# A change to a kernel

A Trainium2 kernel in raw Bass. Each change is traced through the code before it is run; then its result is given, and at the end why.

## The inputs

From the reference program:

~~~python
kernel_name = 'mk_macaron_d2_jaxref_r8_5f0de3'
~~~

The reference program's inputs, by name, type and shape:

~~~text
L0_attn_tokens: float32 [4, 512, 128]
L0_attn_norm_w: float32 [128]
L0_attn_Wq: float32 [128, 1024]
L0_attn_Wkv: float32 [128, 2048]
L0_attn_Wout: float32 [1024, 128]
L0_attn_Wg: float32 [128, 16]
L0_ffn_W1: float32 [512, 128]
L0_ffn_b1: float32 [512]
L0_ffn_W2: float32 [128, 512]
L0_ffn_b2: float32 [128]
L1_attn_ln_gamma: float32 [128]
L1_attn_ln_beta: float32 [128]
L1_attn_w_qkv: float32 [3072, 128]
L1_attn_w_out: float32 [128, 1024]
L1_attn_b_out: float32 [128]
L1_ffn_Wg: float32 [128, 8]
L1_ffn_bg: float32 [8]
L1_ffn_W1: float32 [8, 128, 512]
L1_ffn_W2: float32 [8, 512, 128]
L1_ffn_W3: float32 [8, 128, 512]
~~~

## The kernel

This version passes the check below. Parts that the changes do not touch are left out, as marked.

~~~python
import math
from contextlib import ExitStack
import concourse.bass as bass
from concourse import mybir
from concourse.bass import ds
F32 = mybir.dt.float32
F16 = mybir.dt.float16
BF16 = mybir.dt.bfloat16
I32 = mybir.dt.int32
U32 = mybir.dt.uint32
ALU = mybir.AluOpType
ACT = mybir.ActivationFunctionType
AX = mybir.AxisListType
PHASES = ("ffn", "attn0", "ffn", "moe", "attn1", "moe")
def macaron_block(nc: bass.Bass, ins, out, phases):
    tokens = ins["L0_attn_tokens"]
    NB, SEQ, D = tokens.shape
    P = 128
    TOK = NB * SEQ
    NT = TOK // P
    TPB = SEQ // P
    CH = 512
    NCH = TOK // CH
    TPC = CH // P
    INNER = ins["L0_attn_Wq"].shape[1]
    HEADS = ins["L0_attn_Wg"].shape[1]
    DH = INNER // HEADS
    PAIRS = HEADS // 2
    ITEMS = NB * PAIRS
    DFF = ins["L0_ffn_W1"].shape[0]
    FB = DFF // P
    EXPERTS, _, H = ins["L1_ffn_W1"].shape
    HB = H // P
    TOPK = 2
    ETILES = (TOPK * TOK + EXPERTS * (P - 1)) // P
    W_UP = 64.0
    LN_EPS = 1e-5
    RMS_EPS = 2.0 ** -23
    Q_UP = W_UP * DH ** -0.5
    EXP_LIFT = 4.0
    NEG = -1e30
    assert (P, CH, 2 * DH, TPC, TPB, HB) == (128, 512, 128, 4, 4, 4) and D == P
    ctx = ExitStack()
    with ctx:
        def sb(name, shape, dt):
            return ctx.enter_context(nc.sbuf_tensor(name, shape, dt))
        def sem(name):
            return ctx.enter_context(nc.semaphore(name))
        X = sb("X", [P, NT, D], F32)
        XN = sb("XN", [P, NT, D], F32)
        XTh = sb("XTh", [P, TOK], F16)
        XTl = sb("XTl", [P, TOK], F16)
        T32 = sb("T32", [P, CH], F32)
        ident = sb("ident", [P, P], F32)
        identh = sb("identh", [P, P], F16)
        identb = sb("identb", [P, P], BF16)
        mask_qk = sb("mask_qk", [P, CH], F32)
# ... lines 58 to 61 left out
        before = sb("before", [P, P], F16)
# ... lines 63 to 89 left out
        gates = sb("gates", [P, NT, HEADS], F32)
        E1h = sb("E1h", [P, EXPERTS, H], F16)
        E1l = sb("E1l", [P, EXPERTS, H], F16)
        E3h = sb("E3h", [P, EXPERTS, H], F16)
# ... lines 94 to 109 left out
        ARENA = 22320
        GRING = 3
        XRING = 4
        YRING = 4
# ... lines 114 to 137 left out
        RING = 4
        QKh = carve([RING, 2, CH], F16)
        QKl = carve([RING, 2, CH], F16)
        VH = carve([RING, TPB, 2, DH + 2], F16)
        VL = carve([RING, TPB, 2, DH], F16)
        PCOLS = 1280
        P32 = carve([2, PCOLS], F32)
        PH = carve([2, 2, PCOLS], F16)
        PL = carve([2, 2, PCOLS], F16)
        NM = carve([2, CH], F16)
        MX = carve([TPB, 2, DH], F16)
# ... lines 149 to 153 left out
        MX_DONE = (0, 2, 6, 8)
# ... lines 155 to 169 left out
        XG = carve([XRING, D], F32)
# ... lines 171 to 185 left out
        SA = carve([2, H], F32)
        G32 = carve([2, H], F32)
        GH = carve([GRING, HB, P], F16)
        GL = carve([GRING, HB, P], F16)
        YS = carve([YRING, D], F32)
        ps = ctx.enter_context(nc.psum_tensor("ps", [P, 8, CH], F32))
        x_rows = nc.dram_tensor("x_rows", (TOK, D), F32).ap()
        y_rows = nc.dram_tensor("y_rows", (TOPK * TOK + ETILES * P, D), F32).ap()
# ... lines 194 to 220 left out
        s_ln_tp = sem("ln_tp")
        s_ln_hi = sem("ln_hi")
# ... lines 223 to 287 left out
        def moved(m, slot, t):
            return 16 * (m * ((ETILES + XRING - 1 - slot) // XRING) + (t + XRING - 1 - slot) // XRING)
        def stepper(eng, chain):
            n = [0]
            def step(ins):
                n[0] += 1
                ins.then_inc(chain, 1)
                eng.wait_ge(chain, n[0])
            return step
# ... lines 297 to 302 left out
        def staged(i):
            return stage[:, i // 2, (i % 2) * INNER:(i % 2 + 1) * INNER]
# ... lines 305 to 308 left out
        experts = []
        for w, h, l in (("L1_ffn_W1", E1h, E1l), ("L1_ffn_W3", E3h, E3l)):
            for e in range(0, EXPERTS, 4):
                experts.append((ins[w][e:e + 4].rearrange("e p h -> p e h"), h[:, e:e + 4, :], l[:, e:e + 4, :]))
# ... lines 313 to 316 left out
        def quarter(q):
            i, e = q // 4, q % 4
            return stage[:, i % 2, e * H:(e + 1) * H], experts[i][1][:, e], experts[i][2][:, e]
        NORM_ORDER = ((0, 0), (0, 1), (0, 2), (0, 3), (1, 0), (1, 1), (1, 2), (1, 3), (2, 0), (3, 0), (2, 1), (3, 1),
                      (2, 2), (3, 2), (2, 3), (3, 3), (4, 0), (4, 1), (4, 2), (4, 3), (5, 0), (5, 1), (5, 2), (5, 3))
        NORM_NO = {nc_: i + 1 for i, nc_ in enumerate(NORM_ORDER)}
        TP_BANK = {(0, 0): 2, (0, 1): 3, (0, 2): 2, (0, 3): 3, (1, 0): 2, (3, 2): 2, (2, 3): 3, (3, 3): 2, (4, 0): 2,
                   (5, 3): 2}
        NORM_IN_ATTENTION = (1, 4)
        NORM_ON_DVE = ((2, 3), (3, 3), (4, 0), (5, 3))
        STATS = ({0: (1, 1), 1: (1, 2), 2: (1, 3), 11: (2, 0), 18: (3, 0), 19: (2, 1), 26: (3, 1), 27: (2, 2), 34: (3, 2),
                  35: (2, 3)},
                 {0: (4, 1), 1: (4, 2), 2: (4, 3), 11: (5, 0), 19: (5, 1), 27: (5, 2), 35: (5, 3)})
        FILL = ({0: ("down", 0, 3), 2: ("turn", 1, 1), 3: ("turn", 1, 2), 4: ("turn", 1, 3), 5: ("gate", 0, 1),
# ... lines 331 to 338 left out
        def fill(a, t):
            return FILL[a].get(t, (None, None, None))
        def fill_read(a, t):
            kind, n, c = fill(a, t)
            if kind == "turn":
                return s_ln_lo, NORM_NO[n, c]
            if kind == "up":
                return s_h_lo, NCH * FB + FB * n + c + 1
            if kind == "down":
                return s_x_ffn, NCH * n + c + 1
            if kind == "gate":
                return s_g_exp, c + 1
            return s_r_lg, NCH * n + c + 1
        def tp_bank(n, c):
            return TP_BANK.get((n, c), 1)
        def up_bank(f, c, k):
            if f == 0:
                return (6, 7, 0, 1)[k]
            return 4 + k if c == NCH - 1 else 1
        def dn_bank(f, c):
            return 4 + c % 2 if f == 0 else 1
        def gate_bank(c):
            return 3 if c == 0 else 1
        def route_bank(m, c):
            return 0 if c == NCH - 1 or (m, c) == (0, 2) else 1
        def quarters(t):
            return (t - 2,) if 2 <= t < 26 else ()
        def late_k(a, t):
            p, m, s, v, o = items(t)
            return p is not None and s is not None and not fill(a, t)[0]
        def hidden(f, c, k):
            u = NCH * FB * f + FB * c + k
            if f == 0:
                return u, HH_0[:, c % 2, k, :], HL_0[:, c % 2, k, :]
            return u, HH_1[:, k, :], HL_1[:, k, :]
        def halves(f, c):
            return (HH_0[:, c % 2], HL_0[:, c % 2]) if f == 0 else (HH_1, HL_1)
        LAGS = (0, 1, 2, 3, 4)
        TURNS = ITEMS + LAGS[-1]
        def items(t):
            return tuple(t - lag if 0 <= t - lag < ITEMS else None for lag in LAGS)
        def seq_of(j):
            return j // PAIRS
        def run_items(body):
            for t in range(TURNS):
                body(t)
        MAX_UNITS = (((3, 0),), ((2, 0), (0, 3 * P)), ((1, 0),))
        EXP_UNITS = (((0, 0),), ((1, 0), (3, 3 * P)), ((2, 0),))
        UNIT_AT = (0, CH, 2 * CH)
        UNIT_W = (CH, CH, 2 * P)
        KEY_AT = {k: UNIT_AT[u] + at for u, unit in enumerate(EXP_UNITS) for k, at in unit}
        TLAGS = (0, 1, 2, 3)
        OUT_LAG = 8
        def run_tiles(m, stages):
            for t in range(ETILES + TLAGS[-1]):
                for f, lag in zip(stages, TLAGS):
                    if f is not None and 0 <= t - lag < ETILES:
                        f(t - lag, ETILES * m + t - lag)
        def second_weights(i):
            bank = ps[:, 1 + i % 4, :]
            if i < 6:
                h_, l_, up = ((WQh, WQl, Q_UP), (WKh, WKl, W_UP), (WVh, WVl, W_UP))[i // 2]
                c = CH * (i % 2)
                return h_[:, c:c + CH], l_[:, c:c + CH], bank, up
            c = 4 * (i - 6)
            return WOh[:, c:c + 4], WOl[:, c:c + 4], bank.rearrange("p (c n) -> p c n", c=4), W_UP
        block = ctx.enter_context(nc.Block())
        @block.sync
        def _(sp):
# ... lines 408 to 418 left out
            for dst, src in small:
                sp.dma_start(dst, src, allow_slow_non_contiguous=True).then_inc(s_small_in, 16)
            for i, (src, dst, _, _, _) in enumerate(heads):
                sp.dma_start(dst, src).then_inc(s_wa_in[i], 16)
# ... lines 423 to 440 left out
            def moe(n, m):
                rows = x_rows.rearrange("(t p) d -> p t d", p=P)
                for c in range(NCH):
                    sp.wait_ge(s_ln_xn, NORM_NO[n, c])
                    sp.dma_start(rows[:, TPC * c:TPC * (c + 1), :], XN[:, TPC * c:TPC * (c + 1), :]
                                 ).then_inc(s_x_rows, 16)
                for k in range(YRING):
                    sp.wait_ge(s_y_out[k], moved(m, k, ETILES))
                for c in range(NCH):
                    for j in range(TOPK):
                        at = j * TOK + c * CH
                        sp.dma_start(Yt[:, c, j],
                                     y_rows[at:at + CH].rearrange("(t p) d -> p t d", p=P)).then_inc(s_y_got[c], 16)
# ... lines 454 to 461 left out
        def _(pool):
# ... lines 463 to 467 left out
            g.memset(neghalf[:], -0.5)
            g.tensor_copy(identh[:], ident[:]).then_inc(s_const_pool, 1)
            g.memset(unit[:], 0.0)
            step(g.memset(b1t[:], 0.0))
# ... lines 472 to 492 left out
            def base_add(n, c, row):
                pool.wait_ge(s_ln_xn, NORM_NO[n, c])
                xs = X[:, TPC * c:TPC * (c + 1), :]
                g.tensor_tensor(xs, xs, row.unsqueeze(1).broadcast_to([P, TPC, D]), ALU.add).then_inc(s_x_based, 1)
            def head_low(i):
                _, src, hi, lo, _ = heads[i]
                pool.wait_ge(s_e_up, i - 1)
                g.tensor_tensor(lo, src, hi, ALU.subtract).then_inc(s_lo_pool, 1)
            def quarter_low(q):
                src, hi, lo = quarter(q)
                pool.wait_ge(s_e_up, 2 + q + 1)
                g.tensor_tensor(lo, src, hi, ALU.subtract).then_inc(s_lo_pool, 1)
            def attention_set():
                g.memset(MX, 0.0)
                g.memset(VH, 1.0).then_inc(s_att_set, 1)
            def attention_masks():
                step(g.memset(sel[:], 0.0))
                step(g.memset(sel[0:1], 1.0))
                step(g.memset(sel[DH:DH + 1], 1.0))
                step(g.memset(mask_qk[:], 0.0))
                step(g.memset(mask_kq[:], 0.0))
                g.affine_select(out=mask_qk[:, CH - P:CH], in_=mask_qk[:, CH - P:CH], pattern=[[-1, P]],
                                compare_op=ALU.is_ge, fill=NEG, base=0, channel_multiplier=1)
                step(g.affine_select(out=mask_kq[:], in_=mask_kq[:], pattern=[[1, P]], compare_op=ALU.is_ge, fill=NEG,
                                     base=0, channel_multiplier=-1))
                step(g.tensor_copy(identb[:], ident[:]))
            def routing_tables():
# ... lines 520 to 522 left out
                g.iota(iota_e[:], pattern=[[0, NT], [1, EXPERTS]], base=0, channel_multiplier=0,
                       allow_small_or_imprecise_dtypes=True)
                g.iota(T32[:, 0:P], pattern=[[1, P]], base=0, channel_multiplier=0, allow_small_or_imprecise_dtypes=True)
                g.iota(T32[:, P:P + NT], pattern=[[P, NT]], base=1, channel_multiplier=1,
                       allow_small_or_imprecise_dtypes=True)
                g.iota(pad_row[:], pattern=[[P, ETILES]], base=TOPK * TOK + 1, channel_multiplier=1,
                       allow_small_or_imprecise_dtypes=True)
                step(g.memset(upto[:], 1.0))
                step(g.tensor_copy(row_no[:], T32[:, 0:P]))
# ... lines 532 to 547 left out
            def attention(a):
                def body(t):
                    p, m, s, v, o = items(t)
                    if s is not None:
                        j = ITEMS * a + s
                        b = s & 1
                        for u in range(3):
                            cols = slice(UNIT_AT[u], UNIT_AT[u] + UNIT_W[u])
                            if u == 0:
                                pool.wait_ge(s_ph_act, j + 1)
                            else:
                                pool.wait_ge(s_ex_p, 3 * j + u + 1)
                                g.tensor_copy(PH[:, b, :, cols], P32[:, :, cols]).then_inc(s_ph_pool, 1)
                                pool.wait_ge(s_ph_pool, 2 * j + u)
                            g.tensor_tensor(PL[:, b, :, cols], P32[:, :, cols], PH[:, b, :, cols], ALU.subtract
                                            ).then_inc(s_pl, 1)
                    if a == 0 and t == 0:
                        head_low(3)
                        routing_tables()
                    if a == 0:
                        for q in quarters(t):
                            quarter_low(q)
                    if t - 2 in STATS[a]:
                        n, c = STATS[a][t - 2]
                        if n == 2:
                            base_add(n, c, b2h[:])
                        if n == 4:
                            base_add(n, c, bout[:])
                    if t in STATS[a]:
                        rstd_of(*STATS[a][t])
                run_items(body)
            def moe(m):
                pool.wait_ge(s_r_index, m + 1)
                pool.wait_ge(s_x_rows, 16 * NCH * (m + 1))
                def gather(t):
                    if t >= XRING:
                        pool.wait_ge(s_t_ps, ETILES * m + t - XRING + 1)
                    g.indirect_dma_start(XG[:, t % XRING, :], None, x_rows,
                                         bass.IndirectOffsetOnAxis(ap=row_i[:, 0, t:t + 1], axis=0)
                                         ).then_inc(s_xg_in[t % XRING], 16)
                def scatter(t):
                    pool.wait_ge(s_y_sb, ETILES * m + t + 1)
                    g.indirect_dma_start(y_rows, bass.IndirectOffsetOnAxis(ap=row_i[:, 1, t:t + 1], axis=0),
                                         YS[:, t % YRING, :], None).then_inc(s_y_out[t % YRING], 16)
                for u in range(ETILES + OUT_LAG):
                    if u < ETILES:
                        gather(u)
                    if u >= OUT_LAG:
                        scatter(u - OUT_LAG)
# ... lines 597 to 606 left out
        def _(act):
# ... lines 608 to 611 left out
            def normed(n, c):
                act.wait_ge(s_ln_rstd, NORM_NO[n, c])
                for t in range(TPC * c, TPC * (c + 1)):
                    ins_ = a_.activation(XN[:, t, :], X[:, t, :], ACT.Identity, scale=rstd[:, t:t + 1],
                                         bias=shift[:, t:t + 1])
                ins_.then_inc(s_ln_xn, 1)
            def turned_x(n, c):
                act.wait_ge(s_ln_tp, NORM_NO[n, c])
                o = XTh[:, c * CH:(c + 1) * CH]
                bank = ps[:, tp_bank(n, c), :]
                if n == 1:
                    ins_ = a_.activation(o, bank, ACT.Copy, scale=normw[:])
                elif n == 4:
                    ins_ = a_.activation(o, bank, ACT.Identity, scale=gamma[:], bias=beta[:])
                else:
                    ins_ = a_.activation(o, bank, ACT.Copy)
                ins_.then_inc(s_ln_hi, 1)
            def hidden_high(f, c, k):
                u, hi, _ = hidden(f, c, k)
                act.wait_ge(s_up_ps, u + 1)
                if f == 0 and c >= 2:
                    act.wait_ge(s_dn_ps, c - 1)
                if f == 1 and c >= 1:
                    act.wait_ge(s_dn_ps, NCH + c)
                a_.activation(hi, ps[:, up_bank(f, c, k), :], ACT.Relu).then_inc(s_h_hi, 1)
            def ternary(k):
                act.wait_ge(s_f_tp, k + 1)
                a_.activation((F1, F2)[k][:].rearrange("p a b -> p (a b)"), ps[:, 1 + 3 * k, :], ACT.Copy
                              ).then_inc(s_f_got, 1)
            def gate_exp(c):
                act.wait_ge(s_g_ps, c + 1)
                a_.activation(gates[:, TPC * c:TPC * (c + 1), :].rearrange("p a b -> p (a b)"),
                              ps[:, gate_bank(c), 0:TPC * HEADS], ACT.Exp, scale=-1.0 / W_UP).then_inc(s_g_exp, 1)
            def head_high(i):
                _, src, hi, _, up = heads[i]
                act.wait_ge(s_wa_in[i], 16)
                ins_ = a_.activation(hi, src, ACT.Copy, scale=up)
                if i < 2:
                    ins_.then_inc(s_wa_hi, 1)
                else:
                    a_.activation(src, src, ACT.Copy, scale=up).then_inc(s_e_up, 1)
            def quarter_high(q):
                src, hi, _ = quarter(q)
                act.wait_ge(s_e_in[q // 4 % 2], 16 * (q // 8 + 1))
                a_.activation(hi, src, ACT.Copy, scale=W_UP)
                a_.activation(src, src, ACT.Copy, scale=W_UP).then_inc(s_e_up, 1)
# ... lines 658 to 696 left out
                    def exps(u):
                        j = base + s
                        act.wait_ge(s_st_ps, 3 * j + u + 1)
                        if s >= 1:
                            act.wait_ge(s_pl, 3 * j - 3 + u + 1)
                        a_.activation(P32[:, :, UNIT_AT[u]:UNIT_AT[u] + UNIT_W[u]], ps[:, 4:6, 0:UNIT_W[u]], ACT.Exp
                                      ).then_inc(s_ex_p, 1)
                    def p_high():
                        j = base + s
                        act.wait_ge(s_ex_p, 3 * j + 1)
                        if s >= 2:
                            act.wait_ge(s_av_ps, j - 1)
                        a_.activation(PH[:, s & 1, :, 0:CH], P32[:, :, 0:CH], ACT.Copy).then_inc(s_ph_act, 1)
                    def q_high():
                        j = base + p
                        act.wait_ge(s_q_ps, j + 1)
                        if p >= RING:
                            act.wait_ge(s_st_ps, 3 * (j - RING) + 3)
                        a_.activation(QKh[:, p % RING, 0], ps[:, 0, :], ACT.Copy, scale=1.0 / W_UP).then_inc(s_q_hi, 1)
                    def k_high():
                        j = base + p
                        act.wait_ge(s_k_ps, j + 1)
                        a_.activation(QKh[:, p % RING, 1], ps[:, 1, :], ACT.Copy, scale=1.0 / W_UP).then_inc(s_k_hi, 1)
                    def turned_high():
                        j = base + o
                        act.wait_ge(s_ot_ps, j + 1)
                        if o >= 1:
                            act.wait_ge(s_op_ps, j)
                        a_.activation(OTh, ps[:, 7, :], ACT.Copy).then_inc(s_oth_sb, 1)
                    def v_high():
                        j = base + p
                        act.wait_ge(s_v_ps, j + 1)
                        if p >= RING:
                            act.wait_ge(s_av_ps, j - RING + 1)
                        a_.activation(VH[:, p % RING, :, :, 0:DH],
                                      ps[:, 0, :].rearrange("p (a b c) -> p a b c", a=TPB, b=2), ACT.Copy,
                                      scale=1.0 / W_UP).then_inc(s_v_hi, 1)
                    def minus_max():
                        j = base + m
                        act.wait_ge(s_nm_ps, j + 1)
                        if m >= 2:
                            act.wait_ge(s_st_ps, 3 * (j - 2) + 3)
                        a_.activation(NM[:, m & 1], ps[:, 2, :], ACT.Copy, scale=-1.0, bias=EXP_LIFT
                                      ).then_inc(s_nm_sb, 1)
# ... lines 741 to 774 left out
            def moe(m):
                act.wait_ge(s_r_exp, 2 * m + 1)
                a_.activation(wts[:, 1, :], wts[:, 0, :], ACT.Exp).then_inc(s_r_exp, 1)
                act.wait_ge(s_r_weight, m + 1)
                def token_high(t, w):
                    act.wait_ge(s_t_ps, w + 1)
                    if t >= 2:
                        act.wait_ge(s_b_ps, w - 1)
                    a_.activation(XTt[:, t % 2, 0], ps[:, 7 * (t % 2), 0:P], ACT.Copy).then_inc(s_t_hi, 1)
                def gate(t, w):
                    act.wait_ge(s_a_ps, w + 1)
                    if t >= 2:
                        act.wait_ge(s_g32_rdy, w - 1)
                    a_.activation(SA[:, t % 2, :], ps[:, 1, :], ACT.Silu, scale=wup[:, t:t + 1]).then_inc(s_a_sb, 1)
                def product_high(t, w):
                    act.wait_ge(s_gt_ps, w + 1)
                    if t >= GRING:
                        act.wait_ge(s_y_ps, w - GRING + 1)
                    a_.activation(GH[:, t % GRING].rearrange("p a b -> p (a b)"), ps[:, 3 + t % 2, :], ACT.Copy
                                  ).then_inc(s_g_hi, 1)
                run_tiles(m, (token_high, gate, product_high, None))
# ... lines 796 to 811 left out
        def _(dve):
# ... lines 813 to 829 left out
            def turned_x(n, c):
                dve.wait_ge(s_ln_hi, NORM_NO[n, c])
                h = XTh[:, c * CH:(c + 1) * CH]
                l = XTl[:, c * CH:(c + 1) * CH]
                src = ps[:, tp_bank(n, c), :]
                if n == 1:
                    ins_ = v_.scalar_tensor_tensor(l, src, normw[:], h, ALU.mult, ALU.subtract)
                elif n == 4:
                    step(v_.tensor_scalar(T32[:], src, gamma[:], beta[:], ALU.mult, ALU.add))
                    ins_ = v_.tensor_tensor(l, T32[:], h, ALU.subtract)
                else:
                    ins_ = v_.tensor_tensor(l, src, h, ALU.subtract)
                ins_.then_inc(s_ln_lo, 1)
            def hidden_low(f, c, k):
                u, hi, lo = hidden(f, c, k)
                dve.wait_ge(s_h_hi, u + 1)
                v_.scalar_tensor_tensor(lo, ps[:, up_bank(f, c, k), :], 0.0, hi, ALU.max, ALU.subtract
                                        ).then_inc(s_h_lo, 1)
            def normed(n, c):
                dve.wait_ge(s_ln_rstd, NORM_NO[n, c])
                for t in range(TPC * c, TPC * (c + 1)):
                    ins_ = v_.tensor_scalar(XN[:, t, :], X[:, t, :], mv[:, t, 0:1], rstd[:, t:t + 1], ALU.subtract,
                                            ALU.mult)
                ins_.then_inc(s_ln_xn, 1)
            def x_ffn(f, c):
                dve.wait_ge(s_dn_ps, NCH * f + c + 1)
                dve.wait_ge(s_x_based, NCH * f + c + 1)
                xs = X[:, TPC * c:TPC * (c + 1), :]
                v_.scalar_tensor_tensor(xs, ps[:, dn_bank(f, c), :].rearrange("p (t d) -> p t d", t=TPC), 0.5, xs,
                                        ALU.mult, ALU.add).then_inc(s_x_ffn, 1)
            def head_low(i):
                _, src, hi, lo, up = heads[i]
                dve.wait_ge(s_wa_hi, i + 1)
                v_.scalar_tensor_tensor(lo, src, up, hi, ALU.mult, ALU.subtract).then_inc(s_wa_lo, 1)
            def gate_one(c):
                dve.wait_ge(s_g_exp, c + 1)
                gs = gates[:, TPC * c:TPC * (c + 1), :]
                v_.tensor_scalar(gs, gs, 1.0, None, ALU.add).then_inc(s_g_one, 1)
            def route(m, c):
                dve.wait_ge(s_r_ps, NCH * m + c + 1)
                lg = logits[:, TPC * c:TPC * (c + 1), :]
                src = ps[:, route_bank(m, c), TPC * EXPERTS * c:TPC * EXPERTS * (c + 1)]
                v_.tensor_scalar(lg, src.rearrange("p (t e) -> p t e", t=TPC), 1.0 / W_UP, None, ALU.mult
                                 ).then_inc(s_r_lg, 1)
                dve.wait_ge(s_r_lg, NCH * m + c + 1)
                step(v_.tensor_tensor(lg, lg, bgate[:].unsqueeze(1).broadcast_to([P, TPC, EXPERTS]), ALU.add))
                for t in range(TPC * c, TPC * (c + 1)):
                    ins_ = v_.max(top8[:, t, :], logits[:, t, :])
                step(ins_)
                for t in range(TPC * c, TPC * (c + 1)):
                    ins_ = v_.max_index(idx8[:, t, :], top8[:, t, :], logits[:, t, :])
                step(ins_)
            def ternary(k):
                step(v_.tensor_scalar(f_low[:, k], f_in[:, k], fsm[:, k, 3:4], None, ALU.is_lt))
                v_.scalar_tensor_tensor(f_in[:, k], f_in[:, k], fsm[:, k, 2:3], f_low[:, k], ALU.is_gt, ALU.subtract
                                        ).then_inc(s_f_tern, 1)
            stats(0, 0)
            dve.wait_ge(s_f_in, 32)
            for k in range(2):
                v_.tensor_reduce(fsm[:, k, 0:1], f_in[:, k], AX.XY, ALU.add, apply_absolute_value=True
                                 ).then_inc(s_f_abs, 1)
            stats(0, 1)
# ... lines 892 to 921 left out
            def x_moe(m, c):
                xs = X[:, TPC * c:TPC * (c + 1), :]
                dve.wait_ge(s_y_got[c], 16 * TOPK * (m + 1))
                for j in range(TOPK):
                    if j == 0:
                        dve.wait_ge(s_x_half, NCH * m + c + 1)
                    else:
                        dve.wait_ge(s_x_moe, TOPK * (NCH * m + c) + j)
                    v_.tensor_tensor(xs, xs, Yt[:, c, j], ALU.add).then_inc(s_x_moe, 1)
# ... lines 931 to 951 left out
                    def q_low():
                        j, r = base + p, p % RING
                        dve.wait_ge(s_q_hi, j + 1)
                        v_.scalar_tensor_tensor(QKl[:, r, 0], ps[:, 0, :], 1.0 / W_UP, QKh[:, r, 0], ALU.mult,
                                                ALU.subtract).then_inc(s_q_lo, 1)
                    def k_low():
                        j, r = base + p, p % RING
                        dve.wait_ge(s_k_hi, j + 1)
                        v_.scalar_tensor_tensor(QKl[:, r, 1], ps[:, 1, :], 1.0 / W_UP, QKh[:, r, 1], ALU.mult,
                                                ALU.subtract).then_inc(s_k_lo, 1)
                    def turned_low():
                        dve.wait_ge(s_oth_sb, base + o + 1)
                        v_.tensor_tensor(OTl, ps[:, 7, :], OTh, ALU.subtract).then_inc(s_otl_sb, 1)
                    def v_low():
                        r = p % RING
                        dve.wait_ge(s_v_hi, base + p + 1)
                        v_.scalar_tensor_tensor(VL[:, r].rearrange("p a b c -> p (a b) c"),
                                                ps[:, 0, :].rearrange("p (a c) -> p a c", a=2 * TPB), 1.0 / W_UP,
                                                VH[:, r].rearrange("p a b c -> p (a b) c")[:, :, 0:DH],
                                                ALU.mult, ALU.subtract
                                                ).then_inc(s_v_lo, 1)
# ... lines 973 to 992 left out
                    def add_out():
                        dve.wait_ge(s_op_ps, base + o + 1)
                        if o >= 1:
                            dve.wait_ge(s_x_att, base + o)
                        if a == 1 and o % PAIRS == 0:
                            dve.wait_ge(s_x_based, 2 * NCH + seq_of(o) + 1)
                        q = seq_of(o) * TPB
                        xs = X[:, q:q + TPB, :]
                        v_.scalar_tensor_tensor(xs, ps[:, 1, :].rearrange("p (t d) -> p t d", t=TPB), 1.0 / W_UP, xs,
                                                ALU.mult, ALU.add).then_inc(s_x_att, 1)
# ... lines 1003 to 1099 left out
                v_.tensor_scalar(row_f[:, 0, :], sorted_ps[:, 0, :], -1.0, 0.0, ALU.add, ALU.max)
                v_.scalar_tensor_tensor(row_f[:, 1, :], sorted_ps[:, 3, :], float(TOK), sorted_ps[:, 0, :],
                                        ALU.mult, ALU.add)
                step(v_.scalar_tensor_tensor(row_f[:, 2, :], sorted_ps[:, 0, :], 0.0, pad_row[:], ALU.is_equal, ALU.mult))
                step(v_.scalar_tensor_tensor(row_f[:, 3, :], row_f[:, 1, :], -1.0, row_f[:, 2, :], ALU.add, ALU.add))
                v_.tensor_copy(row_i[:, 0, :], row_f[:, 0, :])
                v_.tensor_copy(row_i[:, 1, :], row_f[:, 3, :]).then_inc(s_r_index, 1)
                step(v_.tensor_tensor(wrow, sorted_ps[:, 1, :], sorted_ps[:, 2, :], ALU.add))
                v_.tensor_scalar(wup, wrow, 1.0 / W_UP, None, ALU.mult).then_inc(s_r_weight, 1)
                dve.wait_ge(s_r_weight, m + 1)
                def token_low(t, w):
                    dve.wait_ge(s_t_hi, w + 1)
                    v_.tensor_tensor(XTt[:, t % 2, 1], ps[:, 7 * (t % 2), 0:P], XTt[:, t % 2, 0], ALU.subtract
                                     ).then_inc(s_t_lo, 1)
                def product(t, w):
                    dve.wait_ge(s_a_sb, w + 1)
                    dve.wait_ge(s_b_ps, w + 1)
                    if t >= 2:
                        dve.wait_ge(s_gt_ps, w - 1)
                    v_.scalar_tensor_tensor(G32[:, t % 2, :], ps[:, 2, :], wup[:, t:t + 1], SA[:, t % 2, :], ALU.mult,
                                            ALU.mult).then_inc(s_g32_rdy, 1)
                def product_low(t, w):
                    g = t % GRING
                    dve.wait_ge(s_g_hi, w + 1)
                    v_.tensor_tensor(GL[:, g].rearrange("p a b -> p (a b)"), ps[:, 3 + t % 2, :],
                                     GH[:, g].rearrange("p a b -> p (a b)"), ALU.subtract).then_inc(s_g_lo, 1)
                    if t in (8, 12, 16, 20):
                        c = t // 4 - 2
                        dve.wait_ge(s_ln_xn, NORM_NO[n, c])
                        xs = X[:, TPC * c:TPC * (c + 1), :]
                        v_.scalar_tensor_tensor(xs, XN[:, TPC * c:TPC * (c + 1), :], 0.5, xs, ALU.mult, ALU.add
                                                ).then_inc(s_x_half, 1)
                def result(t, w):
                    k = t % YRING
                    dve.wait_ge(s_y_ps, w + 1)
                    if t >= YRING:
                        dve.wait_ge(s_y_out[k], moved(m, k, t))
                    v_.tensor_scalar(YS[:, k, :], ps[:, 5 + t % 2, 0:D], 0.5 / W_UP, None, ALU.mult).then_inc(s_y_sb, 1)
                run_tiles(m, (token_low, product, product_low, result))
            attention(0)
            turned_x(3, 2)
            normed(2, 3)
            turned_x(2, 3)
            route(0, 2)
            for k in range(FB):
                hidden_low(1, 3, k)
            x_ffn(1, 3)
            stats(3, 3)
            normed(3, 3)
            turned_x(3, 3)
            route(0, 3)
            moe(3, 0)
            for i in range(8):
                dve.wait_ge(s_w_hi, i + 1)
                hi, lo, src, up = second_weights(i)
                v_.scalar_tensor_tensor(lo, src, up, hi, ALU.mult, ALU.subtract).then_inc(s_w_lo, 1)
            x_moe(0, 0)
            stats(4, 0)
            normed(4, 0)
            turned_x(4, 0)
            attention(1)
            normed(5, 3)
            turned_x(5, 3)
            route(1, 3)
            moe(5, 1)
            for c in range(NCH):
                x_moe(1, c)
        @block.tensor
        def _(pe):
            mm = nc.tensor.matmul
            def turned_x(n, c):
                pe.wait_ge(s_ln_xn, NORM_NO[n, c])
                for i in range(TPC):
                    ins_ = nc.tensor.transpose(ps[:, tp_bank(n, c), i * P:(i + 1) * P], XN[:, TPC * c + i, :], ident[:])
                ins_.then_inc(s_ln_tp, 1)
            def split_mm(dst, sh, sl, mh, ml, inc=None):
                mm(dst, sh, mh, start=True, stop=False)
                mm(dst, sh, ml, start=False, stop=False)
                ins_ = mm(dst, sl, mh, start=False, stop=True)
                if inc is not None:
                    ins_.then_inc(inc, 1)
                return ins_
            def up(f, c, k):
                u, bank = NCH * FB * f + FB * c + k, up_bank(f, c, k)
                pe.wait_ge(s_ln_lo, NORM_NO[2 * f, c])
                if f == 0 and u >= 4:
                    pe.wait_ge(s_h_lo, u - 3)
                mm(ps[:, bank, :].rearrange("p (a b) -> p a b", a=TPC), b1t[:, k, :],
                   unit[:].unsqueeze(1).broadcast_to([P, TPC, P]), start=True, stop=False)
                mm(ps[:, bank, :], F1[:, k, :], XTh[:, c * CH:(c + 1) * CH], start=False, stop=False)
                mm(ps[:, bank, :], F1[:, k, :], XTl[:, c * CH:(c + 1) * CH], start=False, stop=True).then_inc(s_up_ps, 1)
            def down(f, c):
                pe.wait_ge(s_h_lo, NCH * FB * f + FB * (c + 1))
                if f == 0 and c >= 2:
                    pe.wait_ge(s_x_ffn, c - 1)
                hi, lo = halves(f, c)
                for i in range(TPC):
                    for k in range(FB):
                        for part in (hi, lo):
                            ins_ = mm(ps[:, dn_bank(f, c), i * D:(i + 1) * D], part[:, k, i * P:(i + 1) * P],
                                      F2[:, k, :], start=(k == 0 and part is hi), stop=(k == FB - 1 and part is lo))
                ins_.then_inc(s_dn_ps, 1)
            def gate(c):
                pe.wait_ge(s_ln_lo, NORM_NO[1, c])
                for i in range(TPC):
                    tok = slice((TPC * c + i) * P, (TPC * c + i + 1) * P)
                    split_mm(ps[:, gate_bank(c), i * HEADS:(i + 1) * HEADS], XTh[:, tok], XTl[:, tok], WGh[:], WGl[:],
                             s_g_ps if i == TPC - 1 else None)
            def route(m, c):
                pe.wait_ge(s_ln_lo, NORM_NO[3 + 2 * m, c])
                for t in range(TPC * c, TPC * (c + 1)):
                    tok = slice(t * P, (t + 1) * P)
                    split_mm(ps[:, route_bank(m, c), t * EXPERTS:(t + 1) * EXPERTS], XTh[:, tok], XTl[:, tok], RGh[:],
                             RGl[:], s_r_ps if t == TPC * c + TPC - 1 else None)
            pe.wait_ge(s_const_pool, 1)
            pe.wait_ge(s_f_abs, 2)
            for k in range(2):
                ins_ = mm(ps[:, 0, k:k + 1], ones32[:], fsm[:, k, 0:1], start=True, stop=True)
            ins_.then_inc(s_f_sum, 1)
            def ternary(k):
                pe.wait_ge(s_f_tern, k + 1)
                for c in range(FB):
                    ins_ = nc.tensor.transpose(ps[:, 1 + 3 * k, c * P:(c + 1) * P], f_in[:, k, c, :], ident[:])
                ins_.then_inc(s_f_tp, 1)
            turned_x(0, 0)
            ternary(0)
            pe.wait_ge(s_b1_set, 3)
            pe.wait_ge(s_f_got, 1)
            for c in range(NCH):
                up(0, c, 0)
                up(0, c, 1)
                if c >= 1:
                    pe.wait_ge(s_ln_lo, NORM_NO[0, c - 1])
                if c < NCH - 1:
                    turned_x(0, c + 1)
                else:
                    turned_x(1, 0)
                up(0, c, 2)
                up(0, c, 3)
                if c == 0:
                    ternary(1)
                if c == 1:
                    pe.wait_ge(s_f_got, 2)
                if c >= 1:
                    down(0, c - 1)
            pe.wait_ge(s_wa_lo, 4)
            gate(0)
            def attention(a):
                base = a * ITEMS
                pe.wait_ge(s_att_set, a + 1)
                def body(t):
                    p, m, s, v, o = items(t)
                    def project_q():
                        j = base + p
                        if p == 0 and a == 0:
                            pe.wait_ge(s_h_lo, NCH * FB)
                        if p == 0 and a == 1:
                            pe.wait_ge(s_w_lo, 8)
                        if p % PAIRS == 0:
                            pe.wait_ge(s_ln_lo, NORM_NO[NORM_IN_ATTENTION[a], seq_of(p)])
                        if p >= 1:
                            pe.wait_ge(s_v_lo, j)
                        hp = slice((p % PAIRS) * P, (p % PAIRS + 1) * P)
                        seq = slice(seq_of(p) * SEQ, (seq_of(p) + 1) * SEQ)
                        split_mm(ps[:, 0, :], WQh[:, hp], WQl[:, hp], XTh[:, seq], XTl[:, seq], s_q_ps)
                    def project_k():
                        if p > LAGS[-1]:
                            pe.wait_ge(s_x_att, base + p - LAGS[-1])
                        elif fill(a, t - 1)[0]:
                            pe.wait_ge(*fill_read(a, t - 1))
                        hp = slice((p % PAIRS) * P, (p % PAIRS + 1) * P)
                        seq = slice(seq_of(p) * SEQ, (seq_of(p) + 1) * SEQ)
                        split_mm(ps[:, 1, :], WKh[:, hp], WKl[:, hp], XTh[:, seq], XTl[:, seq], s_k_ps)
                    def project_v():
                        pe.wait_ge(s_q_lo, base + p + 1)
                        if p == 0 and a == 0:
                            pe.wait_ge(s_lo_pool, 1)
                        hp = slice((p % PAIRS) * P, (p % PAIRS + 1) * P)
                        for i in range(TPB):
                            k = seq_of(p) * SEQ + i * P
                            tok = slice(k, k + P)
                            split_mm(ps[:, 0, i * P:(i + 1) * P], XTh[:, tok], XTl[:, tok], WVh[:, hp], WVl[:, hp],
                                     s_v_ps if i == TPB - 1 else None)
                    def filled():
# ... lines 1284 to 1300 left out
                    def maxima(u):
# ... lines 1302 to 1309 left out
                        for n_, (i, at) in enumerate(MAX_UNITS[u]):
                            for x in range(2):
                                rows = slice(x * DH, (x + 1) * DH)
                                ins_ = mm(ps[:, 2 + x, at:at + (i + 1) * P], QKh[rows, r, 0, i * P:(i + 1) * P],
                                          QKh[rows, r, 1, 0:(i + 1) * P], start=(n_ == 0),
                                          stop=(n_ == len(MAX_UNITS[u]) - 1))
                        ins_.then_inc(s_mx_ps, 1)
                    def max_rows():
                        pe.wait_ge(s_mx_red, 8 * (base + m) + 8)
                        for i in range(TPB):
                            ins_ = mm(ps[:, 2, i * P:(i + 1) * P], MX[:, i].rearrange("p x d -> p (x d)"), identh[:],
                                      start=True, stop=True)
                        ins_.then_inc(s_nm_ps, 1)
                    def scores(u):
# ... lines 1324 to 1330 left out
                        for n_, (k, at) in enumerate(EXP_UNITS[u]):
                            w = SEQ - k * P
                            blk = slice(k * P, (k + 1) * P)
                            for part in range(4):
                                for x in range(2):
# ... lines 1336 to 1338 left out
                                    else:
                                        keys = (QKl if part == 1 else QKh)[rows, r, 1, blk]
                                        queries = (QKl if part == 2 else QKh)[rows, r, 0, k * P:SEQ]
                                    mm(ps[:, 4 + x, at:at + w], keys, queries, start=(n_ == 0 and part == 0),
                                       stop=False)
                    def score_masks(u):
                        for n_, (k, at) in enumerate(EXP_UNITS[u]):
                            for x in range(2):
                                ins_ = mm(ps[:, 4 + x, at:at + P], identb[:], mask_kq[:], start=False,
                                          stop=(n_ == len(EXP_UNITS[u]) - 1))
                        ins_.then_inc(s_st_ps, 1)
                    def outputs(x):
                        j, r, b = base + v, v % RING, v & 1
                        if x == 0:
                            pe.wait_ge(s_pl, 3 * j + 3)
                            if v >= 1:
                                pe.wait_ge(s_o_ev, j)
                        elif v >= 1:
                            pe.wait_ge(s_otl_sb, j)
                        for i in range(TPB):
                            c = i * (DH + 1)
                            for k in range(i + 1):
                                at = KEY_AT[k] + (i - k) * P
                                ph_, pl_ = PH[:, b, x, at:at + P], PL[:, b, x, at:at + P]
                                mm(ps[:, 6 + x, c:c + DH + 1], ph_, VH[:, r, k, x, 0:DH + 1], start=(k == 0), stop=False)
                                mm(ps[:, 6 + x, c:c + DH], ph_, VL[:, r, k, x, :], start=False, stop=False)
                                ins_ = mm(ps[:, 6 + x, c:c + DH + 1], pl_, VH[:, r, k, x, 0:DH + 1], start=False,
                                          stop=(k == i))
                        if x == 1:
                            ins_.then_inc(s_av_ps, 1)
                    def turn_outputs():
                        pe.wait_ge(s_o_ev, base + o + 1)
                        for i in range(TPB):
                            ins_ = nc.tensor.transpose(ps[:, 7, i * P:(i + 1) * P],
                                                       O32[:, i].rearrange("p x d -> p (x d)"), ident[:])
                        ins_.then_inc(s_ot_ps, 1)
                    def project_out():
                        pe.wait_ge(s_otl_sb, base + o + 1)
                        if o == 0 and a == 0:
                            pe.wait_ge(s_lo_pool, 2)
                        if fill(a, t)[0]:
                            pe.wait_ge(*fill_read(a, t))
                        elif p is not None:
                            pe.wait_ge(s_k_lo, base + p + 1)
                        else:
                            pe.wait_ge(s_x_att, base + o)
                        for i in range(TPB):
                            blk = slice(i * P, (i + 1) * P)
                            split_mm(ps[:, 1, i * D:(i + 1) * D], OTh[:, blk], OTl[:, blk],
                                     WOh[:, o % PAIRS], WOl[:, o % PAIRS], s_op_ps if i == TPB - 1 else None)
                    if s is not None:
                        scores(0)
                    if m is not None:
                        maxima(0)
                    if s is not None:
                        score_masks(0)
                    if p is not None:
                        project_q()
                        if not late_k(a, t):
                            project_k()
                    if o is not None:
                        turn_outputs()
                    if s is not None:
                        scores(1)
                    if m is not None:
                        maxima(1)
                    if s is not None:
                        score_masks(1)
                    if late_k(a, t):
                        project_k()
                    if p is not None:
                        project_v()
                    filled()
                    if s is not None:
                        scores(2)
                    if m is not None:
                        maxima(2)
                    if s is not None:
                        score_masks(2)
                    if v is not None:
                        outputs(0)
                    if m is not None:
                        max_rows()
                    if v is not None:
                        outputs(1)
                    if o is not None:
                        project_out()
                run_items(body)
            def moe(m):
                pe.wait_ge(s_r_hot, m + 1)
                mm(ps[:, 3, 0:NT * EXPERTS], before[:], hoth.rearrange("p t e -> p (t e)"), start=True, stop=False)
                for t in range(NT - 1):
                    mm(ps[:, 3, (t + 1) * EXPERTS:NT * EXPERTS].rearrange("p (t e) -> p t e", e=EXPERTS), onesh[:],
                       hoth[:, t, :].unsqueeze(1).broadcast_to([P, NT - 1 - t, EXPERTS]), start=False,
                       stop=(t == NT - 2))
                for t in range(NT):
                    ins_ = mm(ps[:, 4, 0:EXPERTS], onesh[:], hoth[:, t, :], start=(t == 0), stop=(t == NT - 1))
                ins_.then_inc(s_r_rank, 1)
                for j in (1, 0):
                    pe.wait_ge(s_r_row, TOPK * m + 2 - j)
                    sets = 3 + j
                    for t in range(NT):
                        ins_ = mm(ps[:, 5, 0:sets * ETILES], in_row[:, j * NT + t, :],
                                  in_tile[:, j * NT + t, 0:sets, :].rearrange("p a b -> p (a b)"),
                                  start=(j == 1 and t == 0), stop=(j == 0 and t == NT - 1))
                ins_.then_inc(s_r_sum, 1)
                pe.wait_ge(s_r_tile, m + 1)
                offsets = []
                def load_offsets(t):
                    _, at = nc.values_load_multi_w_load_instructions(
                        tile_ei[0:1, t:min(t + 8, ETILES)], engines=(mybir.EngineType.PE,), min_val=0,
                        max_val=(EXPERTS - 1) * H,
                        skip_runtime_bounds_check_because="VectorE clamps the expert to the last one before it scales")
                    offsets.extend(at)
                load_offsets(0)
                def turned_token(t, w):
                    pe.wait_ge(s_xg_in[t % XRING], moved(m, t % XRING, t + 1))
                    if t >= 2:
                        pe.wait_ge(s_t_lo, w - 1)
                    nc.tensor.transpose(ps[:, 7 * (t % 2), 0:P], XG[:, t % XRING, :], ident[:]).then_inc(s_t_ps, 1)
                def up(t, w):
                    k, e = t % 2, offsets[t]
                    pe.wait_ge(s_t_lo, w + 1)
                    if t >= 1:
                        pe.wait_ge(s_a_sb, w)
                    split_mm(ps[:, 1, :], XTt[:, k, 0], XTt[:, k, 1], E1h[:].rearrange("p e h -> p (e h)")[:, ds(e, H)],
                             E1l[:].rearrange("p e h -> p (e h)")[:, ds(e, H)], s_a_ps)
                    if t >= 1:
                        pe.wait_ge(s_g32_rdy, w)
                    split_mm(ps[:, 2, :], XTt[:, k, 0], XTt[:, k, 1], E3h[:].rearrange("p e h -> p (e h)")[:, ds(e, H)],
                             E3l[:].rearrange("p e h -> p (e h)")[:, ds(e, H)], s_b_ps)
                    if t % 8 == 5 and t + 3 < ETILES:
                        load_offsets(t + 3)
                def turned_product(t, w):
                    k = t % 2
                    pe.wait_ge(s_g32_rdy, w + 1)
                    if t >= 2:
                        pe.wait_ge(s_g_lo, w - 1)
                    for f in range(HB):
                        ins_ = nc.tensor.transpose(ps[:, 3 + k, f * P:(f + 1) * P], G32[:, k, f * P:(f + 1) * P], ident[:])
                    ins_.then_inc(s_gt_ps, 1)
                def down(t, w):
                    k, g, e = t % 2, t % GRING, offsets[t]
                    pe.wait_ge(s_g_lo, w + 1)
                    if t >= 2:
                        pe.wait_ge(s_y_sb, w - 1)
                    dst = ps[:, 5 + k, 0:D]
                    for f in range(HB):
                        wh = E2h[:].rearrange("p e c d -> p (e c d)")[:, ds(e + f * D, D)]
                        wl = E2l[:].rearrange("p e c d -> p (e c d)")[:, ds(e + f * D, D)]
                        mm(dst, GH[:, g, f, :], wh, start=(f == 0), stop=False)
                        mm(dst, GH[:, g, f, :], wl, start=False, stop=False)
                        ins_ = mm(dst, GL[:, g, f, :], wh, start=False, stop=(f == HB - 1))
                    ins_.then_inc(s_y_ps, 1)
                run_tiles(m, (turned_token, up, turned_product, down))
            attention(0)
            turned_x(3, 2)
            turned_x(2, 3)
            pe.wait_ge(s_v_lo, ITEMS)
            route(0, 2)
            for k in range(FB):
                up(1, 3, k)
            pe.wait_ge(s_x_att, ITEMS)
            down(1, 3)
            pe.wait_ge(s_ln_lo, NORM_NO[3, 2])
            turned_x(3, 3)
            route(0, 3)
            pe.wait_ge(s_lo_pool, 2 + 4 * len(experts))
            moe(0)
            pe.wait_ge(s_w1_in, 32)
            flat = stage[:].rearrange("p a b -> p (a b)")
            for i in range(8):
                if i >= 4:
                    pe.wait_ge(s_w_lo, i - 3)
                for b in range(4):
                    c = 4 * i + b
                    ins_ = nc.tensor.transpose(ps[:, 1 + i % 4, b * P:(b + 1) * P], flat[:, c * P:(c + 1) * P], ident[:])
                ins_.then_inc(s_w_tp, 1)
            turned_x(4, 0)
            attention(1)
            turned_x(5, 3)
            pe.wait_ge(s_v_lo, 2 * ITEMS)
            route(1, 3)
            moe(1)
def kernel(**inputs):
    import numpy as _np
    import concourse.bacc as _bacc
    from concourse import mybir as _mybir
    from concourse.bass_utils import run_bass_kernel_spmd as _run
    nc = _bacc.Bacc("TRN2", target_bir_lowering=False, num_devices=1)
    arrays, args = {}, {}
    for name, a in inputs.items():
        a = _np.ascontiguousarray(a)
        arrays[f"in_{name}"] = a
        args[name] = nc.dram_tensor(f"in_{name}", a.shape, _mybir.dt.from_np(a.dtype), kind="ExternalInput").ap()
    shape = inputs["L0_attn_tokens"].shape
    out = nc.dram_tensor("out_x", shape, _mybir.dt.float32, kind="ExternalOutput").ap()
    macaron_block(nc, args, out, PHASES)
    return _run(nc, [arrays], core_ids=[0]).results[0]["out_x"]
~~~

## The check

Each version is built for the chip and then run in the instruction-level simulator with its race detector on. The run must end, and the outputs must be finite and agree with the reference within bounds. A version can fail by a data race, a semaphore race, a deadlock, NaN or inf, wrong values, a read of memory that it has not written, or a refusal by the build. The simulator fills memory that was never written with NaN and refuses most reads of bytes that still belong to an earlier tile. The race detector takes semaphore waits and drains, with what follows from them, as order. Queue order serves between TensorE's matmuls and transposes, except in the row-tile case below; on another engine it does not order a compute instruction's write after an earlier compute instruction's read, whatever the distance. It also counts as data races, when nothing orders them, two engines on one PSUM bank and 32-partition quadrant, reads included; two matmuls from different row tiles of one tiling mode into one bank and quadrant; and two Pool instructions in which different Q7 cores both read or both write the same 16 partitions, the cores being counted from each operand's start partition. A wait on an engine's compute instruction covers its earlier compute instructions. Most reads of SBUF or PSUM bytes last written under another tensor's name are refused, padding included.

## Change 1, to the kernel above

~~~diff
--- before.py
+++ after.py
@@ -1179,6 +1179,9 @@
                 if inc is not None:
                     ins_.then_inc(inc, 1)
                 return ins_
+            def turn_over(n, bank):
+                for _ in range(n):
+                    mm(ps[:, bank, :], identh[:], XTh[:, 0:CH], start=True, stop=True)
             def up(f, c, k):
                 u, bank = NCH * FB * f + FB * c + k, up_bank(f, c, k)
                 pe.wait_ge(s_ln_lo, NORM_NO[2 * f, c])
@@ -1425,6 +1428,7 @@
                         project_out()
                 run_items(body)
             def moe(m):
+                turn_over(9, 6)
                 pe.wait_ge(s_r_hot, m + 1)
                 mm(ps[:, 3, 0:NT * EXPERTS], before[:], hoth.rearrange("p t e -> p (t e)"), start=True, stop=False)
                 for t in range(NT - 1):
@@ -1434,6 +1438,7 @@
                 for t in range(NT):
                     ins_ = mm(ps[:, 4, 0:EXPERTS], onesh[:], hoth[:, t, :], start=(t == 0), stop=(t == NT - 1))
                 ins_.then_inc(s_r_rank, 1)
+                turn_over(38, 6)
                 for j in (1, 0):
                     pe.wait_ge(s_r_row, TOPK * m + 2 - j)
                     sets = 3 + j
@@ -1442,6 +1447,7 @@
                                   in_tile[:, j * NT + t, 0:sets, :].rearrange("p a b -> p (a b)"),
                                   start=(j == 1 and t == 0), stop=(j == 0 and t == NT - 1))
                 ins_.then_inc(s_r_sum, 1)
+                turn_over(14, 6)
                 pe.wait_ge(s_r_tile, m + 1)
                 offsets = []
                 def load_offsets(t):
@@ -1493,15 +1499,21 @@
                 run_tiles(m, (turned_token, up, turned_product, down))
             attention(0)
             turned_x(3, 2)
+            turn_over(6, 6)
             turned_x(2, 3)
             pe.wait_ge(s_v_lo, ITEMS)
+            turn_over(4, 6)
             route(0, 2)
+            turn_over(2, 6)
             for k in range(FB):
                 up(1, 3, k)
+            turn_over(4, 3)
             pe.wait_ge(s_x_att, ITEMS)
             down(1, 3)
             pe.wait_ge(s_ln_lo, NORM_NO[3, 2])
+            turn_over(12, 6)
             turned_x(3, 3)
+            turn_over(5, 6)
             route(0, 3)
             pe.wait_ge(s_lo_pool, 2 + 4 * len(experts))
             moe(0)
@@ -1514,10 +1526,14 @@
                     c = 4 * i + b
                     ins_ = nc.tensor.transpose(ps[:, 1 + i % 4, b * P:(b + 1) * P], flat[:, c * P:(c + 1) * P], ident[:])
                 ins_.then_inc(s_w_tp, 1)
+            turn_over(32, 7)
             turned_x(4, 0)
+            turn_over(7, 7)
             attention(1)
+            turn_over(5, 6)
             turned_x(5, 3)
             pe.wait_ge(s_v_lo, 2 * ITEMS)
+            turn_over(4, 6)
             route(1, 3)
             moe(1)
 def kernel(**inputs):
~~~

### Trace

1. The hunks, in order.
- A helper `turn_over(n, bank)` is added. It issues n matmuls with stationary `identh[:]`, moving `XTh[:, 0:CH]`, into `ps[:, bank, :]`, start and stop both true, with no wait and no increment.
- `moe(m)` start: 9 into bank 6. After the `s_r_rank` increment: 38 into bank 6. After the `s_r_sum` increment: 14 into bank 6.
- After `attention(0)`: 6 into bank 6 behind `turned_x(3, 2)`, 4 into bank 6 before `route(0, 2)`, 2 into bank 6 before the `up(1, 3, k)` loop, 4 into bank 3 behind it, 12 into bank 6 before `turned_x(3, 3)`, 5 into bank 6 before `route(0, 3)`.
- After the second weights: 32 into bank 7 before `turned_x(4, 0)`, then 7 into bank 7 between it and `attention(1)`.
- After `attention(1)`: 5 into bank 6 before `turned_x(5, 3)`, 4 into bank 6 before `route(1, 3)`.

2. Legality. `identh` is [128, 128] F16 and `XTh[:, 0:512]` is F16. The output is 512 fp32, which is 2048 bytes, one bank. The Trainium skill's PSUM page allows one bank per matmul output. `identh` is written by Pool with `.then_inc(s_const_pool, 1)`, and PE runs `pe.wait_ge(s_const_pool, 1)` at its start. Operands and space are in order.

3. Accumulation state. A start matmul clears the written-bits of the whole bank on the 32-partition quadrants that it writes, here all four. Does an open group lie in the chosen bank? At `turn_over(38, 6)` the finished groups are in banks 3 and 4. At `turn_over(14, 6)` the group in bank 5 has had its last stop. Banks 6, 3 and 7 hold no open group at the printed call sites, and later users such as `outputs` (`start=(k == 0)`) and `down` (`start=(f == 0)`) start afresh.

4. Bank 6 behind `attention(0)`. NCH is 4 (TPC 4, STATS chunks 0 to 3), so NB is 4. The STATS keys reach 35, consistent with ITEMS = 32 and TURNS = 36. The last `outputs(0)` writes bank 6 and its evacuation lies in left-out lines, but at t = 35, o = 31, PE runs `pe.wait_ge(s_o_ev, base + o + 1)`, 32. The evacuation signalled by `s_o_ev` is therefore done before `turn_over(6, 6)`. The same wait with 64 serves the calls after `attention(1)`.

5. Banks around the last FFN chunk. `up_bank(1, 3, k)` gives 4, 5, 6, 7. `turn_over(2, 6)` precedes these, with no reader of bank 6 pending. `turn_over(4, 3)` follows `turned_x(2, 3)` on bank 3, which ACT and DVE read. `up(1, 3, 0)` has waited `s_ln_lo >= NORM_NO[2, 3]`, 15, and DVE's low part waits ACT's `s_ln_hi`. Both reads are covered. `turn_over(12, 6)` follows `down(1, 3)`, which waited for `s_h_lo` of all four hidden blocks, so bank 6 has been read out. `turn_over(5, 6)` follows only transposes into bank 2.

6. Banks in `moe`. Tile results use 5 + t % 2, and all additions stand before `run_tiles`. For m = 0 the readers of bank 6 are those closed in step 5. For m = 1 they are those of `attention(1)`, closed by `s_o_ev`. DVE's printed `result` read comes behind `s_y_ps`, later in PE order. Nothing meets in bank 6.

7. Bank 7 after `moe(0)`. Odd tiles transpose into bank 7, with readers `token_high` and `token_low`. `up(t, w)` waits `s_t_lo >= w + 1` for every tile, the last included. DVE's low part follows `s_t_hi`. `turn_over(32, 7)` finds bank 7 free, and the second weights use banks 1 to 4 only.

8. Now the read side: who writes `XTh[:, 0:512]`? ACT's `turned_x(n, 0)` does, behind `act.wait_ge(s_ln_tp, NORM_NO[n, c])`. Order numbers: (3,0) is 10, (3,2) is 14, (2,3) is 15, (3,3) is 16, (4,0) is 17, (5,0) is 21, (5,3) is 24.

9. Calls after `attention(0)` and in `moe(0)`. The chunk was last rewritten for (3,0), number 10. The following transposes are (3,2), (2,3), (3,3), whose writes go to columns 1024 and up. `filled` is partly left out, so its own waits are not read here. From `up(1, 3, 0)` on, PE has passed `s_ln_lo >= 15`, which covers number 10. For the first six matmuls, the last `s_otl_sb` wait rests on a DVE instruction; where DVE did (3,0) lies in left-out lines, at a turn near 18 to 20 by STATS, well before turn 35. No fault is shown there.

10. `turn_over(32, 7)` reads chunk 0 before `turned_x(4, 0)`. Can ACT overwrite it during these reads? ACT's write for (4,0) waits for `s_ln_tp >= 17`, incremented by the fourth transpose of `turned_x(4, 0)`, issued after the 32 matmuls. The Trainium skill's TensorE page says matmuls complete in program order, and a wait on an engine's compute instruction covers its earlier compute instructions. Closed.

11. `turn_over(7, 7)` stands on the other side of that increment. PE order is: four transposes, the last with `.then_inc(s_ln_tp, 1)` making 17, then seven matmuls reading `XTh[:, 0:512]`. ACT order is: `act.wait_ge(s_ln_tp, 17)`, then, for n == 4, `a_.activation(o, bank, ACT.Identity, scale=gamma[:], bias=beta[:])` with o = `XTh[:, 0:512]`. Does anything put the seven reads after this write?
The waits that would are `s_ln_hi` or `s_ln_lo` at 17. PE's first printed one is in `project_q`: `pe.wait_ge(s_ln_lo, NORM_NO[NORM_IN_ATTENTION[a], seq_of(p)])`, inside `attention(1)`, after the seven.
Does anything put the write after the reads? ACT's wait at 17 covers only the transposes and what precedes them. The seven carry no increment, so no wait of ACT before that write can rest on them. A later PE increment would have to come from `attention(1)`, whose first turn needs `s_ln_lo` 17, which itself follows ACT's write. No order exists in either direction: same bytes, PE read and ACT write.

12. The left-out ACT lines cannot alter this. DVE's printed `turned_x(4, 0)` waits `s_ln_hi >= 17`, which comes only after ACT's (4,0) write. An order through another engine would still need a PE signal after the seven.

13. Remaining places. `turn_over(5, 6)` and `turn_over(4, 6)` after `attention(1)` read chunk 0 as left by (5,0), number 21. The only turn after the first of them is (5,3), columns 1536 and up; none follows the second. The same holds for `moe(1)`. None of these shows a second fault.

14. Weighing. Values would stay right, since nobody reads what the added matmuls leave in PSUM, and no semaphore count changes, so no hang is expected. The seven reads straight after `turned_x(4, 0)` collide with ACT's rewrite of `XTh[:, 0:512]` on every schedule. The forecast is a data race in SBUF between TensorE and ScalarE.

Verdict before the run: it fails with a data race (chance of passing: 4 in 100).

### Result

The version failed with a data race.

~~~text
RaceCondition: Single-core race (core 0)
WRITE(XTh) without proper synchronization with prior op READ(XTh) which is PE instruction #6324, but this WRITE is only synchronized with PE instructions through #6317.
Prior Instruction I-17439 :  PE Matmult out=[dt.float32@ps_set+3584:[[4096, 128], [1, 512]]] in=[dt.float16@XTh_set:[[2048, 128], [1, 512]], dt.float16@identh_set:[[128, 128], [1, 128]]] start_tensor_calc=True stop_tensor_calc=True tile_size=(128, 128) tile_position=(0, 0) 
Current Instruction I-3157 : ACT Activation wait:S[ln_tp]>=17 out=[dt.float16@XTh_set:[[2048, 128], [1, 512]]] in=[dt.float32@ps_set+1024:[[4096, 128], [1, 512]], dt.float32@beta_set:[[1, 128], [1, 1]], dt.float32@gamma_set:[[1, 128], [1, 1]], 0] func=ActivationFunctionType.Identity  update:S[ln_hi]++1
~~~

## Why change 1 failed

Another version passed the same check. Against the failing version:

~~~diff
--- before.py
+++ after.py
@@ -1181,7 +1181,7 @@
                 return ins_
             def turn_over(n, bank):
                 for _ in range(n):
-                    mm(ps[:, bank, :], identh[:], XTh[:, 0:CH], start=True, stop=True)
+                    mm(ps[:, bank, :], identh[:], E1h[:, 0, :], start=True, stop=True)
             def up(f, c, k):
                 u, bank = NCH * FB * f + FB * c + k, up_bank(f, c, k)
                 pe.wait_ge(s_ln_lo, NORM_NO[2 * f, c])
~~~

The message names the pair. The prior PE matmul writes `ps` at offset 3584 = 7 × 512, so bank 7. It reads `XTh` columns 0 to 511 with `identh`, which is `mm(ps[:, bank, :], identh[:], XTh[:, 0:CH], ...)`. The write is ACT's `turned_x(4, 0)`, waiting `ln_tp >= 17`, reading bank 2 (offset 1024) with `gamma` and `beta`. The fourth transpose of PE's `turned_x(4, 0)` raises `s_ln_tp` to 17. `turn_over(7, 7)` follows it, seven matmuls without an increment. ACT is ordered only through #6317, and #6324 = #6317 + 7 is the last of the seven. PE waits `s_ln_lo >= 17` only in `project_q`, after those reads, so neither side is ordered.

The deciding rule comes from the check's text and the message: a wait on an engine's compute instruction covers it and the engine's earlier compute instructions, not later ones.

The repair's one line reads `E1h[:, 0, :]` instead. The printed writer, `quarter_high`, serves the quarters of attention 0, long before this point. The conflicting access is gone, so this is a cure.

A chip has the same unordered read, but the output is dead: bank 7 is next rewritten by matmuls with `start=True`, and the read does not disturb ACT's write. By the code only the checker objects. Not run.

The trace in hindsight. The forecast was right. Step 11 decided it: seven reads behind the increment to 17, with the `s_ln_lo` wait only in `attention(1)`. The message confirms the count, the bank and ACT's wait value. Step 9 rested on left-out lines for where DVE handles (3,0), "near 18 to 20 by STATS", and step 13 on left-out ordering for (5,0). The failing run does not settle the second, since the checker stopped before the calls after `attention(1)`; the passing version no longer has these `XTh` reads.

To carry over. When filler matmuls are placed after an instruction that signals another engine, check whether their operands are what that engine rewrites on the signal, even if their output is discarded. The signal covers only what precedes it.
